# A change to a kernel

A Trainium2 kernel in Tile. Each change is traced through the code before it is run; then its result is given, and at the end why.

## The inputs

From the reference program:

~~~python
kernel_name = 'mk_conv_preact_d2_conv_nhwc256_9b78ad'
~~~

The reference program's inputs, by name, type and shape:

~~~text
x: float32 [32, 32, 64, 256]
L0_conv_z: float32 [32, 256, 16]
L0_conv_W1: float32 [16, 128]
L0_conv_b1: float32 [128]
L0_conv_g1: float32 [128]
L0_conv_be1: float32 [128]
L0_conv_W2: float32 [128, 12288]
L0_conv_b2: float32 [12288]
L0_conv_Wb1: float32 [16, 128]
L0_conv_bb1: float32 [128]
L0_conv_gb1: float32 [128]
L0_conv_beb1: float32 [128]
L0_conv_Wb2: float32 [128, 64]
L0_conv_bb2: float32 [64]
L1_conv_z: float32 [32, 256, 16]
L1_conv_W1: float32 [16, 128]
L1_conv_b1: float32 [128]
L1_conv_g1: float32 [128]
L1_conv_be1: float32 [128]
L1_conv_W2: float32 [128, 12288]
L1_conv_b2: float32 [12288]
L1_conv_Wb1: float32 [16, 128]
L1_conv_bb1: float32 [128]
L1_conv_gb1: float32 [128]
L1_conv_beb1: float32 [128]
L1_conv_Wb2: float32 [128, 64]
L1_conv_bb2: float32 [64]
~~~

## The kernel

This version passes the check below. Lines that stand in the diff are not repeated here, as marked.

~~~python
from contextlib import ExitStack
import concourse.bass as bass
import concourse.tile as tile
from concourse import mybir
from concourse.masks import make_identity
from concourse._compat import with_exitstack
FP = mybir.dt.float32
AF = mybir.ActivationFunctionType
ALU = mybir.AluOpType
AX = mybir.AxisListType
PSUM = bass.MemoryType.PSUM
DRAM = bass.MemoryType.DRAM
P = 128
# ... lines 14 to 47 stand in the diff
    hp = ctx.enter_context(tc.tile_pool(name="h", bufs=2))
# ... lines 49 to 80 stand in the diff
    for n, par in enumerate(layers):
        b2.append(const.tile([P, K, C], FP, name=f"b2_{n}"))
    def load_b2(n):
        nc.sync.dma_start(out=b2[n], in_=layers[n]["b2"])
    def load_hidden(i):
        h = hp.tile([P, 2, 2, M], FP, tag="hT", name="hT")
        nc.sync.dma_start(
            out=h.rearrange("p b a m -> p b (a m)"), in_=hd[i].rearrange("b p f -> p b f")
# ... lines 89 to 104 stand in the diff
        for r in (0, R):
            nc.sync.dma_start(
                out=t["wc"][r : r + A + 1], in_=par["wc"]
            )
        for name in ("vec", "Wb2"):
            shape = list(par[name].shape)
            t[name] = stage.tile(shape, FP, name=f"{name}_{n}")
            nc.sync.dma_start(out=t[name], in_=par[name])
        return t
    def center(stage, t, n):
        wc = t["wc"]
        m = stage.tile([R + A + 1, 2], FP, name=f"wm_{n}")
        nc.vector.tensor_reduce(m, wc, AX.X, ALU.add)
# ... lines 118 to 131 stand in the diff
            for k in range(NBLK // 2):
                for r in range(0, P, C):
                    for j in range(2):
                        rows = slice(j * R, j * R + A + 1)
                        nc.tensor.matmul(
                            self.p1[r : r + C, 2 * j + k],
                            self.zt[rows, k * P + r : k * P + r + C],
                            self.t["wc"][rows],
                            start=True,
                            stop=True,
                        )
            nc.scalar.activation(self.sq, self.p1.rearrange("p k n h -> p (k n) h"), AF.Square)
        def sums(self):
            self.var = self.stage.tile([P, NBLK * 2], FP, tag="var", name="var", bufs=3)
            w = P
            while w > 1:
                w //= 2
                to = self.sq[:, :, 0:w] if w > 1 else self.var[:, :, None]
                nc.gpsimd.tensor_tensor(to, self.sq[:, :, 0:w], self.sq[:, :, w : 2 * w], ALU.add)
        def root(self):
            nc.scalar.activation(self.var, self.var, AF.Sqrt, bias=eps, scale=1.0 / P)
# ... lines 153 to 164 stand in the diff
                    nc.tensor.transpose(p2[:, net, k * P : (k + 1) * P], hs[:, 2 * k + net, :], ident)
            for net in range(2):
                nc.scalar.activation(
                    self.ht[net],
                    p2[:, net, :],
                    AF.Relu,
                    bias=self.t["vec"][:, 2 * net + 1 : 2 * net + 2],
                    scale=self.t["vec"][:, 2 * net : 2 * net + 1],
                )
            nc.sync.dma_start(
                out=hd[self.i].rearrange("b p f -> p b f"),
# ... lines 176 to 195 stand in the diff
                    out=bd[self.i][b].rearrange("t o l -> o t l"),
                    in_=self.bs[b * C : (b + 1) * C].rearrange("p t a m -> p t (a m)"),
                )
# ... lines 199 to 234 stand in the diff
            small.append(load_small(stage, layers[1], 1))
            load(2)
# ... lines 237 to 248 stand in the diff
                            load_z(s // ZB + NZ)
                else:
                    if s - 1 in made:
# ... lines 252 to 345 stand in the diff
            u, h = divmod(v, NH)
            bts[v] = bp.tile([P, CH, LT], FP, tag="bt", name="bt")
            for t in range(NT):
                src = bd[u // 2][u % 2, t, h * CH : (h + 1) * CH, :]
                nc.sync.dma_start(
                    out=bts[v][t * S : (t + 1) * S],
                    in_=bass.AP(src.tensor, src.offset, [[0, S]] + list(src.ap)),
                )
        def add_bias(v):
            y = residual(v)
# ... lines 356 to 408 stand in the diff
            (k0, h0), (k1, h1) = (((1, even), (2, even)), ((0, odd), (1, odd)), ((2, odd), (0, even)))[kind]
            for k in range(OG):
                w = w2[:, o0 + k, :]
# ... lines 412 to 418 stand in the diff
            def add(rows, a):
                nc.vector.tensor_tensor(
                    place(rows, a),
                    pg[rows].rearrange("p o (t m) -> p t m o", t=NT),
                    b2[n][rows, kind, None, None, o0 : o0 + OG].to_broadcast(
                        [rows.stop - rows.start, NT, MT, OG]
                    ),
                    ALU.add,
                )
            def add_scalar(rows, a):
                for k in range(OG):
                    nc.scalar.activation(
                        place(rows, a)[:, :, :, k],
                        pg[rows, k].rearrange("p (t m) -> p t m", t=NT),
                        AF.Identity,
# ... lines 434 to 445 stand in the diff
                p0, p1 = q * EB // 2 - 1, (q + 1) * EB // 2
                for p in range(p0, p1 + 1):
                    n0, n1 = max(2 * p - 1, q * EB), min(2 * p + 3, (q + 1) * EB)
                    a = CH + p * F + (n0 - (2 * p - 1)) * CH
# ... lines 450 to 456 stand in the diff
                            skip_group_check=True,
                        )
# ... lines 459 to 473 stand in the diff
                load_bias(v + 1)
        def after(v):
            u, h = divmod(v, NH)
            store(v)
            if v + 2 < NH * U:
# ... lines 479 to 541 stand in the diff
    import numpy as np
    p = {k: np.asarray(inputs[f"L{n}_conv_{k}"]) for k in (
        "z", "W1", "b1", "g1", "be1", "W2", "b2", "Wb1", "bb1", "gb1", "beb1", "Wb2", "bb2"
    )}
# ... lines 546 to 553 stand in the diff
        "vec": np.stack(
            [p["g1"], p["be1"], p["gb1"], p["beb1"], np.concatenate([p["bb2"], p["bb2"]])], 1
        ),
        "W2": p["W2"].reshape(h, c, c, K).transpose(0, 2, 3, 1).reshape(h, c, K * c),
        "b2": np.stack([np.concatenate([b2[i], b2[j]]) for i, j in ((1, 2), (0, 1), (2, 0))], 1),
        "Wb2": p["Wb2"],
    }
# ... lines 561 to 571 stand in the diff
    nc = bacc.Bacc("TRN2", target_bir_lowering=False, num_devices=1, dynamic_dma_scratch_size=1024)
    ap = {
        n: nc.dram_tensor(f"in_{n}_dram", a.shape, mybir.dt.from_np(a.dtype), kind="ExternalInput").ap()
        for n, a in arrays.items()
    }
# ... lines 577 to 583 stand in the diff
    arrays = {
        f"L{n}_conv_{k}": np.ascontiguousarray(a)
        for n in range(2)
        for k, a in _parameters(inputs, n).items()
    }
    return arrays | _orders(np.asarray(inputs["x"]))
# ... lines 590 to 597 stand in the diff
    nc = _program(arrays)
    r = run(nc, [{f"in_{n}_dram": a for n, a in arrays.items()}], core_ids=[0])
    return _result(r.results[0]["out_0_dram"])
~~~

## The check

Each version is built for the chip and then run in the instruction-level simulator with its race detector on. The run must end, and the outputs must be finite and agree with the reference within bounds. A version can fail by a data race, a semaphore race, a deadlock, NaN or inf, wrong values, a read of memory that it has not written, or a refusal by the build. The simulator fills memory that was never written with NaN and refuses most reads of bytes that still belong to an earlier tile. Tile gives a tile its slot at its first write; tiles of one tag take their slots in the order in which the code first writes them, while other ready work may be reordered; a deadlock over slots is found when the kernel is built.

## Change 1, to the kernel above

~~~diff
--- before.py
+++ after.py
@@ -14,34 +14,40 @@
 K = 3
 G = 32
 NT = 4
+NQ = 4
 NH = 2
 OG = 8
 EPS = 1e-5
 PARAMS = ("z", "wc", "vec", "W2", "b2", "Wb2")
 @with_exitstack
-def conv_layers(ctx: ExitStack, tc: tile.TileContext, xs: bass.AP, xp: bass.AP, layers: list, out: bass.AP):
+def conv_layers(
+    ctx: ExitStack, tc: tile.TileContext, xs: bass.AP, xp: bass.AP, xg: bass.AP, layers: list, out: bass.AP
+):
     nc = tc.nc
-    B, _, M, S = xp.shape
-    SH, C, L = S // 2, P // 2, 2 * M
+    UL, _, _, MH, S = xp.shape
+    MT = MH - 2
+    C, LT = P // 2, 2 * MT
+    L, M = NQ * LT, NT * MT
+    BG = UL // NQ
     A = layers[0]["z"].shape[0]
     E = L // G
-    LT = L // NT
-    MT = M // NT
     CH = C // NH
     EB = 512 // CH
     NB = LT // EB
-    GT = G // NT
+    GT = G // NQ
     F = 4 * CH
     WT = CH + MT * F + CH
     NL = len(layers)
-    U = NL * B
-    SV = 4
-    BLK = 2 * L
+    U = NL * UL
+    BLK = 2 * 2 * M
     NBLK = BLK // P
     NZ = 3
     ZB = 2
     R = 32
     RING = 3
+    GE = C * E
+    N1 = BG * GE
+    LAND = 4
     assert 2 * C == P and NT * S == P and M == P and BLK == 512 and EB == 2 * E
     const = ctx.enter_context(tc.tile_pool(name="const", bufs=1))
     big = ctx.enter_context(tc.tile_pool(name="big", bufs=1))
@@ -49,32 +55,41 @@
     dram = ctx.enter_context(tc.tile_pool(name="dram", bufs=1, space=DRAM))
     ps_g = ctx.enter_context(tc.tile_pool(name="ps_g", bufs=3, space=PSUM))
     ps_c = ctx.enter_context(tc.tile_pool(name="ps_c", bufs=2, space=PSUM))
-    x1 = [dram.tile([NH, P, CH * LT], FP, name=f"x1_{b}") for b in range(B)]
-    x1p = [dram.tile([P, S, M], FP, name=f"x1p_{b}") for b in range(B)]
-    hd = [dram.tile([2, P, L], FP, name=f"hd_{i}") for i in range(U // 2)]
+    x1 = [dram.tile([NH, P, CH * LT], FP, name=f"x1_{u}") for u in range(UL)]
+    x1p = [dram.tile([P, S, NQ * MT], FP, name=f"x1p_{b}") for b in range(BG * NT)]
+    hd = [dram.tile([2, P, 2 * M], FP, name=f"hd_{i}") for i in range(U // 2)]
     bd = [dram.tile([2, NT, C, LT], FP, name=f"bd_{i}") for i in range(U // 2)]
     w2 = big.tile([P, C, K * C], FP, name="w2t")
-    xn = big.tile([P, 2, M + 2, S], FP, name="xn")
-    room = big.tile([P, SH * L + RING * CH * LT], FP, name="room")
-    xt = room[:, 0 : S * M].rearrange("p (k s m) -> p k s m", k=2, m=M)
-    xq = room[:, 0 : S * M].rearrange("p (k m s) -> p k m s", k=2, s=S)
-    ys = room[:, S * M :].rearrange("p (r o l) -> p r o l", r=RING, l=LT)
+    xn = big.tile([P, 2, NT, MH, S], FP, name="xn")
+    half = NT // 2 * MH * S
+    raw = big.tile([P, half], FP, name="raw")
+    land = big.tile([P, half], FP, name="land")
+    ring = big.tile([P, RING * CH * LT], FP, name="ring")
+    ys = ring.rearrange("p (r o l) -> p r o l", r=RING, l=LT)
+    wall = big.tile([P, NT, WT], FP, name="wall")
     hs = {}
-    wall = big.tile([P, NT, WT], FP, name="wall")
     gmean = const.tile([P, G, S], FP, name="gmean")
     rstd = const.tile([P, G, S], FP, name="rstd")
-    parts = const.tile([P, GT, B, NH, 6], FP, name="parts")
-    first_parts = parts.rearrange("p g b h f -> p (g b h f)")[:, 0 : GT * B * 6]
-    first_parts = first_parts.rearrange("p (g b h f) -> p g b h f", g=GT, h=1, f=6)
-    prep = const.tile([P, 6, GT], FP, name="prep")
+    parts = const.tile([P, 2, GT, BG, NH, 6], FP, name="parts")
+    GF = (11, 7, 7, 7)
+    first_parts = const.tile([P, GF[0], BG, 6], FP, name="first_parts")
+    prep = const.tile([P, 4 * G], FP, name="prep")
     ident = const.tile([P, P], FP, name="ident")
     make_identity(nc, ident)
     ones = const.tile([P, P], FP, name="ones")
     nc.vector.memset(ones, 1.0)
     eps = const.tile([P, 1], FP, name="eps")
     nc.vector.memset(eps, EPS)
+    same = const.tile([P, NT, S], FP, name="same")
+    nc.vector.tensor_reduce(same[:, 0], ident.rearrange("p (t s) -> p s t", t=NT), AX.X, ALU.add)
+    nc.vector.tensor_scalar(same[:, 0], same[:, 0], 1.0 / NT, None, ALU.mult)
+    for t in range(1, NT):
+        nc.vector.tensor_copy(same[:, t], same[:, 0])
     def at(tile_ap, dims):
         return bass.AP(tile_ap.tensor, tile_ap.offset, [tile_ap.ap[0]] + dims)
+    def place_of(u):
+        n, r = divmod(u, UL)
+        return (n, *divmod(r, BG))
     def load_w2(n, o0, o1):
         nc.sync.dma_start(out=w2[:, o0:o1, :], in_=layers[n]["W2"][:, o0:o1, :])
     b2 = []
@@ -89,16 +104,26 @@
         )
         for b in range(2):
             hs[2 * i + b] = h[:, b]
-    def load_pairs(u, k):
-        if u < B:
-            nc.sync.dma_start(out=xq[:, k], in_=xp[u][:, k * M // 2 : (k + 1) * M // 2, :])
-        else:
-            nc.sync.dma_start(out=xt[:, k], in_=x1p[u - B][:, k * SH : (k + 1) * SH, :])
+    def by_slot(buf):
+        return buf.rearrange("p (t j s) -> p t j s", t=NT // 2, s=S)
+    def by_sample(buf):
+        return buf.rearrange("p (t s j) -> p t s j", t=NT // 2, s=S)
+    def load_half(u, k, buf=None):
+        buf = raw if buf is None else buf
+        n, q, bg = place_of(u)
+        if n == 0:
+            nc.sync.dma_start(out=by_slot(buf), in_=xp[u][:, k * NT // 2 : (k + 1) * NT // 2])
+            return
+        j0, j1 = int(q == 0), MH - int(q == NQ - 1)
+        for t in range(NT // 2):
+            src = x1p[bg * NT + k * NT // 2 + t]
+            m0 = q * MT - 1
+            nc.sync.dma_start(out=by_sample(buf)[:, t, :, j0:j1], in_=src[:, :, m0 + j0 : m0 + j1])
     def residual(v):
         return ys[:, v % RING]
     def load_residual(v):
         u, h = divmod(v, NH)
-        nc.sync.dma_start(out=residual(v), in_=xs[:, v] if u < B else x1[u - B][h])
+        nc.sync.dma_start(out=residual(v), in_=xs[:, v] if u < UL else x1[u - UL][h])
     def load_small(stage, par, n):
         t = {"wc": stage.tile([R + A + 1, 2, P], FP, name=f"wc_{n}")}
         nc.gpsimd.memset(t["wc"], 0.0)
@@ -118,14 +143,16 @@
         nc.vector.tensor_scalar(m, m, -1.0 / P, None, ALU.mult)
         nc.vector.tensor_tensor(wc, wc, m[:, :, None].to_broadcast([R + A + 1, 2, P]), ALU.add)
     class Hidden:
-        def __init__(self, stage, zts, small, i):
-            self.stage, self.i, self.t = stage, i, small[i // (B // 2)]
+        def __init__(self, stage, zts, small, spare, i):
+            self.stage, self.i, self.t = stage, i, small[i // (UL // 2)]
             self.zt = zts[i // ZB % NZ][:, i % ZB * 2 * P : (i % ZB + 1) * 2 * P]
-            flat = xn.rearrange("p b m s -> p (b m s)")
+            flat = xn[:, 1].rearrange("p t j s -> p (t j s)")
             w = 2 * NBLK * P
             self.sq = flat[:, i % 2 * w : (i % 2 + 1) * w].rearrange("p (n h) -> p n h", h=P)
-            self.ht = [flat[:, (4 + j) * BLK : (5 + j) * BLK] for j in (i % 6, 6 + i % 2)]
-            self.bs = flat[:, 6 * w + i % 8 * L : 6 * w + (i % 8 + 1) * L]
+            first = flat[:, 2 * w + i % 3 * BLK : 2 * w + (i % 3 + 1) * BLK]
+            self.ht = [first, spare[i % 2]]
+            r = 2 * w + 3 * BLK + i % 3 * BLK // 2
+            self.bs = flat[:, r : r + BLK // 2]
             self.bs = self.bs.rearrange("p (t a m) -> p t a m", t=NT, a=2)
         def project(self):
             self.p1 = ps_g.tile([P, NBLK, 2, P], FP, tag="pg", name="p1")
@@ -153,12 +180,8 @@
         def scale(self):
             nc.vector.reciprocal(self.var, self.var)
             hs, p1 = self.sq, self.p1.rearrange("p k n h -> p (k n) h")
-            n = NBLK
-            nc.vector.tensor_tensor(
-                hs[:, 0:n], p1[:, 0:n], self.var[:, 0:n, None].to_broadcast([P, n, P]), ALU.mult
-            )
-            for k in range(n, 2 * NBLK):
-                nc.scalar.activation(hs[:, k], p1[:, k], AF.Copy, scale=self.var[:, k : k + 1])
+            n = 2 * NBLK
+            nc.vector.tensor_tensor(hs, p1, self.var[:, :, None].to_broadcast([P, n, P]), ALU.mult)
             p2 = ps_g.tile([P, 2, BLK], FP, tag="pg", name="p2")
             for k in range(NBLK):
                 for net in range(2):
@@ -176,20 +199,22 @@
                 in_=self.ht[0].rearrange("p (b f) -> p b f", b=2),
             )
         def bias(self):
-            p3 = ps_c.tile([P, L], FP, tag="pc", name="p3")
+            n = 2 * M
+            p3 = ps_c.tile([P, n], FP, tag="pc", name="p3")
             for b in range(2):
                 nc.tensor.matmul(
                     p3[b * C : (b + 1) * C],
                     self.t["Wb2"],
-                    self.ht[1][:, b * L : (b + 1) * L],
+                    self.ht[1][:, b * n : (b + 1) * n],
                     start=True,
                     stop=True,
                 )
-            nc.scalar.activation(
+            nc.vector.tensor_scalar(
                 self.bs,
                 p3.rearrange("p (a t m) -> p t a m", a=2, t=NT),
-                AF.Identity,
-                bias=self.t["vec"][:, 4:5],
+                self.t["vec"][:, 4:5],
+                None,
+                ALU.add,
             )
             for b in range(2):
                 nc.sync.dma_start(
@@ -199,36 +224,99 @@
     def bn_stats(out, y, g):
         e = E // 2
         nc.vector.bn_stats(out, y.rearrange("p o (a m) -> p o a m", a=2)[:, :, :, g * e : (g + 1) * e])
-    def first_phase(first_weights):
-        NQ = NH * B // SV
-        w = SV * CH * LT
-        places = [r.rearrange("p t w -> p (t w)") for r in [wall]]
-        places = [places[0][:, 0:w], places[0][:, w : 2 * w], room[:, 0:w]]
-        places = [places[q % 3] for q in range(NQ - 1)] + [xn.rearrange("p b m s -> p (b m s)")[:, 0:w]]
-        xv = [r.rearrange("p (v o l) -> p v o l", v=SV, l=LT) for r in places]
-        xu = [r.rearrange("p (u c l) -> p u c l", c=C, l=LT) for r in places]
-        def load(q, step=SV):
-            for j in range(0, SV, step):
-                nc.sync.dma_start(
-                    out=xv[q][:, j : j + step], in_=xs[:, q * SV + j : q * SV + j + step]
+    class Spread:
+        def __init__(self, st, g0):
+            self.g0, self.n = g0, st.shape[1]
+            st = st.rearrange("p g (x two f) -> p g (x two) f", two=2, f=3)
+            self.means, self.squares = st[:, :, :, 1], st[:, :, :, 2]
+            self.m, self.v, self.d = (prep[:, k * G + g0 : k * G + g0 + self.n] for k in range(3))
+            self.steps = [self.merge, self.mean, self.around, self.variance, self.root]
+            self.steps += [self.expand, self.spread, self.keep]
+        def next(self):
+            if self.steps:
+                self.steps.pop(0)()
+        def merge(self):
+            means, squares = self.means, self.squares
+            shape = [P, self.n, means.shape[2]]
+            m, v, d = self.m, self.v, self.d
+            nc.vector.tensor_reduce(m, means, AX.X, ALU.add)
+            nc.vector.tensor_scalar(m, m, 1.0 / shape[2], None, ALU.mult)
+            nc.vector.tensor_reduce(v, squares, AX.X, ALU.add)
+            nc.vector.tensor_tensor(means, means, m[:, :, None].to_broadcast(shape), ALU.subtract)
+            nc.vector.tensor_tensor(means, means, means, ALU.mult)
+            nc.vector.tensor_reduce(d, means, AX.X, ALU.add)
+            nc.vector.tensor_scalar(v, v, 1.0 / N1, None, ALU.mult)
+            nc.vector.scalar_tensor_tensor(v, d, 1.0 / shape[2], v, ALU.mult, ALU.add)
+        def over(self, x):
+            ps = ps_c.tile([P, G], FP, tag="pc", name="over")
+            nc.tensor.matmul(
+                ps[:, 0 : self.n], same.rearrange("p t s -> p (t s)"), x, start=True, stop=True
+            )
+            return ps[:, 0 : self.n]
+        def mean(self):
+            self.ps = self.over(self.m)
+        def around(self):
+            m, v, d = self.m, self.v, self.d
+            nc.vector.tensor_tensor(d, self.ps, m, ALU.subtract)
+            nc.vector.tensor_tensor(m, m, d, ALU.add)
+            nc.vector.tensor_tensor(d, d, d, ALU.mult)
+            nc.vector.tensor_tensor(v, v, d, ALU.add)
+        def variance(self):
+            self.ps = self.over(self.v)
+        def root(self):
+            nc.scalar.activation(self.v, self.ps, AF.Sqrt, bias=eps)
+        def expand(self):
+            nc.vector.reciprocal(self.v, self.v)
+            shape = [P, self.n, S]
+            for to, x in ((gmean, self.m), (rstd, self.v)):
+                nc.vector.tensor_tensor(
+                    to[:, self.g0 : self.g0 + self.n],
+                    same[:, 0:1].to_broadcast(shape),
+                    x[:, :, None].to_broadcast(shape),
+                    ALU.mult,
                 )
-        def work(stage):
+        def spread(self):
+            self.to = []
+            for to in (gmean, rstd):
+                ps = ps_c.tile([P, 512 // S, S], FP, tag="pc", name="spread")
+                gs = slice(self.g0, self.g0 + self.n)
+                nc.tensor.matmul(ps[:, 0 : self.n], ones, to[:, gs], start=True, stop=True)
+                self.to.append((to[:, gs], ps[:, 0 : self.n]))
+        def keep(self):
+            for to, ps in self.to:
+                nc.scalar.copy(to, ps)
+    def first_stats():
+        return first_parts.rearrange("p g b f -> p g (b f)")
+    def first_phase(first_weights, starting):
+        n0 = GF[0]
+        w = n0 * GE
+        flat = wall.rearrange("p t w -> p (t w)")
+        places = [flat[:, 0:w], flat[:, w : 2 * w], ring[:, 0:w]]
+        order = (0, 1, 2, 0, 1, 2, 0, 2)
+        xv = [places[order[q]].rearrange("p (g x) -> p g x", x=GE) for q in range(BG)]
+        def load(q, step=n0):
+            for g in range(0, n0, step):
+                g1 = min(g + step, n0)
+                nc.sync.dma_start(out=xv[q][:, g:g1], in_=xg[:, q, g:g1])
+        with tc.tile_pool(name="stage", bufs=1) as stage:
             zts = []
             for j in range(NZ):
                 zts.append(stage.tile([R + A + 1, ZB * BLK // 2], FP, name=f"zt_{j}"))
                 nc.gpsimd.memset(zts[j], 1.0)
             def load_z(b):
                 if b * ZB < U // 2:
-                    n, i = divmod(b * ZB, B // 2)
+                    n, i = divmod(b * ZB, UL // 2)
                     z = layers[n]["z"][:, i * BLK : (i + ZB) * BLK].rearrange("a (k j f) -> a k j f", k=ZB, j=2)
                     for j in range(2):
                         nc.sync.dma_start(
                             out=zts[b % NZ][j * R : j * R + A].rearrange("a (k f) -> a k f", k=ZB),
                             in_=z[:, :, j],
                         )
+            spare = [ring[:, w : w + BLK], stage.tile([P, BLK], FP, name="ht")]
+            assert w + BLK <= RING * CH * LT
             small = [load_small(stage, layers[0], 0)]
             load_z(0)
-            load(0, 1)
+            load(0, 3)
             for j in range(1, NZ):
                 load_z(j)
             load(1)
@@ -237,12 +325,12 @@
             for n in range(NL):
                 load_b2(n)
             made = {}
-            def step(s, half):
-                if half == 0:
+            def step(s, part):
+                if part == 0:
                     if s - 1 in made:
                         made[s - 1].root()
                     if s < U // 2:
-                        made[s] = Hidden(stage, zts, small, s)
+                        made[s] = Hidden(stage, zts, small, spare, s)
                         made[s].project()
                         made[s].sums()
                         if s % ZB == ZB - 1:
@@ -252,94 +340,42 @@
                         made[s - 1].scale()
                     if s - 2 in made:
                         made.pop(s - 2).bias()
-            SQ = SV // NH * GT
-            first, last = 1, (NQ - 3) * SQ
             n = U + 4
-            when = {first + k * (last - first) // n: k for k in range(n)}
-            for i in range(NQ * SQ):
-                if i in (0, first + n):
-                    k = int(i > 0)
-                    center(stage, small[k], k)
-                if i in when:
-                    step(*divmod(when[i], 2))
-                if i == (NQ - 2) * SQ:
-                    first_weights()
-                if i == (NQ - 1) * SQ:
-                    batches(first_parts, B - SV // NH)
-                u, g = divmod(i, GT)
-                q, j = divmod(u, SV // NH)
-                bn_stats(first_parts[:, g, u, 0, :], xu[q][:, j], g)
-                if i % SQ < SQ - 1:
-                    continue
-                if q + 3 < NQ:
-                    load(q + 3)
-                if q == NQ - 9:
-                    load_w2(0, 0, CH)
-                if q == NQ - 6:
-                    for j in range(2):
-                        load_hidden(j)
-                if q == NQ - 2:
-                    for k in range(2):
-                        load_pairs(0, k)
-                    load_w2(0, CH, C)
-                    for v in range(2):
-                        load_residual(v)
-        with tc.tile_pool(name="stage", bufs=1) as stage:
-            work(stage)
-    def halves(parts, u0, u1):
-        st = parts[:, :, u0:u1].rearrange("p g b h (two f) -> p g (b h two) f", two=2)
-        return st[:, :, :, 1], st[:, :, :, 2], [P, GT, st.shape[2]]
-    def batches(parts, u1):
-        means, squares, shape = halves(parts, 0, u1)
-        n = shape[2]
-        m, v, d = prep[:, 0], prep[:, 1], prep[:, 2]
-        nc.vector.tensor_reduce(m, means, AX.X, ALU.add)
-        nc.vector.tensor_scalar(m, m, 1.0 / n, None, ALU.mult)
-        nc.vector.tensor_reduce(v, squares, AX.X, ALU.add)
-        nc.vector.tensor_tensor(means, means, m[:, :, None].to_broadcast(shape), ALU.subtract)
-        nc.vector.tensor_tensor(means, means, means, ALU.mult)
-        nc.vector.tensor_reduce(d, means, AX.X, ALU.add)
-        nc.vector.tensor_scalar(v, v, 1.0 / (u1 * C * E), None, ALU.mult)
-        nc.vector.scalar_tensor_tensor(v, d, 1.0 / n, v, ALU.mult, ALU.add)
-    def last_batches(parts, u0):
-        n = 2 * parts.shape[3] * B
-        means, squares, shape = halves(parts, u0, B)
-        m, v, s, w, d = (prep[:, k] for k in (0, 1, 3, 4, 5))
-        nc.vector.tensor_tensor(means, means, m[:, :, None].to_broadcast(shape), ALU.subtract)
-        nc.vector.tensor_reduce(s, means, AX.X, ALU.add)
-        nc.vector.tensor_tensor(means, means, means, ALU.mult)
-        nc.vector.tensor_reduce(d, means, AX.X, ALU.add)
-        nc.vector.tensor_reduce(w, squares, AX.X, ALU.add)
-        nc.vector.tensor_scalar(v, v, u0 / B, None, ALU.mult)
-        nc.vector.scalar_tensor_tensor(v, d, 1.0 / n, v, ALU.mult, ALU.add)
-        nc.vector.scalar_tensor_tensor(v, w, 1.0 / (B * C * E), v, ALU.mult, ALU.add)
-        nc.vector.scalar_tensor_tensor(m, s, 1.0 / n, m, ALU.mult, ALU.add)
-        nc.vector.scalar_tensor_tensor(d, s, -1.0 / n / n, s, ALU.mult, ALU.mult)
-        nc.vector.tensor_tensor(v, v, d, ALU.add)
-    def diagonals():
-        m, v = prep[:, 0], prep[:, 1]
-        nc.scalar.activation(v, v, AF.Sqrt, bias=eps)
-        nc.vector.reciprocal(v, v)
-        one = ident.rearrange("p (t s) -> p t s", t=NT)
-        shape = [P, NT, GT, S]
-        for g in range(GT):
-            nc.scalar.activation(
-                gmean.rearrange("p (t g) s -> p t g s", t=NT)[:, :, g], one, AF.Copy, scale=m[:, g : g + 1]
-            )
-        nc.vector.tensor_tensor(
-            rstd.rearrange("p (t g) s -> p t g s", t=NT),
-            one[:, :, None, :].to_broadcast(shape),
-            v[:, None, :, None].to_broadcast(shape),
-            ALU.mult,
-        )
-    def spread(steps, w):
-        for to, step in zip((gmean, rstd), steps):
-            ps = ps_g.tile([P, G, S], FP, tag="pg", name="spread")
-            for g in [b + k for b in (0, G // 2) for k in range(0, G // 2, step)]:
-                gs = slice(g, min(g + step, g // (G // 2) * G // 2 + G // 2))
-                for r in range(0, P, w):
-                    nc.tensor.matmul(ps[r : r + w, gs], ones[:, r : r + w], to[:, gs], start=True, stop=True)
-            nc.scalar.copy(to, ps)
+            last = 50
+            total = BG * n0
+            done = 0
+            spread = Spread(first_stats(), 0)
+            for i in range(n):
+                if i in (0, 20):
+                    center(stage, small[i // 20], i // 20)
+                step(*divmod(i, 2))
+                while done < min(total, (i + 1) * total // last):
+                    q, g = divmod(done, n0)
+                    nc.vector.bn_stats(first_parts[:, g, q], xv[q][:, g])
+                    done += 1
+                    if g < n0 - 1:
+                        continue
+                    if q + 3 < BG:
+                        load(q + 3)
+                    if q == 2:
+                        load_w2(0, 0, CH)
+                    if q == 4:
+                        for j in range(2):
+                            load_hidden(j)
+                        load_half(0, 0)
+                        load_half(0, 1, land)
+                    if q == BG - 2:
+                        load_w2(0, CH, C)
+                    if q == BG - 1:
+                        for v in range(2):
+                            load_residual(v)
+                if done == total:
+                    spread.next()
+                    if len(spread.steps) == 1:
+                        spread.next()
+                first_weights(i - 44)
+                if not spread.steps:
+                    starting(i - last - 7)
     with tc.manual_schedule():
         bts = {}
         def load_bias(v):
@@ -356,53 +392,59 @@
             nc.gpsimd.tensor_tensor(y, y, bts.pop(v), ALU.add)
         def store(v):
             u, h = divmod(v, NH)
-            to = x1[u][h] if u < B else out[:, v - NH * B]
+            to = x1[u][h] if u < UL else out[:, v - NH * UL]
             nc.sync.dma_start(out=to, in_=residual(v))
         def store_pairs(v, some):
             u, h = divmod(v, NH)
-            if not 0 <= u < B:
+            if u >= UL:
                 return
+            _, q, bg = place_of(u)
             for k in some:
                 t, a = divmod(k, 2)
                 nc.sync.dma_start(
-                    out=x1p[u][
-                        a * C + h * CH : a * C + (h + 1) * CH, :, t * MT : (t + 1) * MT
+                    out=x1p[bg * NT + t][
+                        a * C + h * CH : a * C + (h + 1) * CH, :, q * MT : (q + 1) * MT
                     ].rearrange("o s m -> s o m"),
                     in_=residual(v)[t * S : (t + 1) * S, :, a * MT : (a + 1) * MT],
                 )
-        def normalize(u, k):
-            if u < B:
-                gs, ss = slice(k * G // 2, (k + 1) * G // 2), slice(0, S)
-                o = xn[:, u % 2, 1 : M + 1].rearrange("p (g e) s -> p g e s", g=G)[:, gs]
-                i = xq[:, k].rearrange("p (g e) s -> p g e s", e=E // 2)
+        def edges(u):
+            _, q, bg = place_of(u)
+            if bg < 2:
+                for j, at_edge in ((0, q == 0), (MH - 1, q == NQ - 1)):
+                    if at_edge:
+                        nc.gpsimd.memset(xn[:, u % 2, :, j], 0.0)
+        def normalize_inner(eng, u, buf, t, g0, g1):
+            n, q, _ = place_of(u)
+            e = E // 2
+            j = slice(1 + g0 * e, 1 + g1 * e)
+            k = t % (NT // 2)
+            tables = [x[:, q * GT + g0 : q * GT + g1] for x in (gmean, rstd)]
+            o = xn[:, u % 2, t, j].rearrange("p (g e) s -> p g e s", e=e)
+            if n == 0:
+                i = by_slot(buf)[:, k, j].rearrange("p (g e) s -> p g e s", e=e)
+                tables = [x[:, :, None, :] for x in tables]
             else:
-                gs, ss = slice(0, G), slice(k * SH, (k + 1) * SH)
-                o = xn[:, u % 2, 1 : M + 1, ss].rearrange("p (g e) s -> p s g e", g=G)
-                i = xt[:, k].rearrange("p s (g e) -> p s g e", g=G)
-            for st, op in ((gmean, ALU.subtract), (rstd, ALU.mult)):
-                b = st[:, gs, ss]
-                b = b[:, :, None, :] if u < B else b.rearrange("p g s -> p s g")[:, :, :, None]
-                nc.gpsimd.tensor_tensor(o, i, b.to_broadcast(list(o.shape)), op)
+                o = o.rearrange("p g e s -> p s g e")
+                i = by_sample(buf)[:, k, :, j].rearrange("p s (g e) -> p s g e", e=e)
+                tables = [x.rearrange("p g s -> p s g")[:, :, :, None] for x in tables]
+            for b, op in zip(tables, (ALU.subtract, ALU.mult)):
+                eng.tensor_tensor(o, i, b.to_broadcast(list(o.shape)), op)
                 i = o
-        def normalize_first(u, stage, eng):
-            x = (
-                xq.rearrange("p k m s -> p (k m) s")
-                if u < B
-                else xt.rearrange("p k s m -> p m (k s)")
-            )
-            x = x.rearrange("p (g e) s -> p g e s", g=G)
-            to = xn[:, u % 2, 1 : M + 1].rearrange("p (g e) s -> p g e s", g=G)
-            g0, g1 = ((-1, 3), (3, 5), (5, 7))[stage]
-            for t in range(NT):
-                gs = slice(max(t * GT + g0, 0), t * GT + g1 + int(t == NT - 1 and g1 == GT - 1))
-                o, i = to[:, gs], x[:, gs]
-                for st, op in ((gmean, ALU.subtract), (rstd, ALU.mult)):
-                    eng.tensor_tensor(o, i, st[:, gs, None, :].to_broadcast(list(o.shape)), op)
-                    i = o
-            if stage == 2:
-                for k in range(2):
-                    load_pairs(u + 1, k)
-                next_pairs(u + 1, 0)
+        def normalize_edges(eng, u, k, buf):
+            n, q, _ = place_of(u)
+            ts = slice(k * NT // 2, (k + 1) * NT // 2)
+            j = slice(0 if q else MH - 1, MH if q < NQ - 1 else 1, MH - 1)
+            g = slice(q * GT - 1 if q else GT, min((q + 1) * GT + 1, G) if q < NQ - 1 else q * GT, GT + 1)
+            o = xn[:, u % 2, ts, j]
+            i = by_slot(buf)[:, :, j] if n == 0 else by_sample(buf)[:, :, :, j].rearrange("p t s j -> p t j s")
+            for x, op in ((gmean, ALU.subtract), (rstd, ALU.mult)):
+                eng.tensor_tensor(o, i, x[:, None, g].to_broadcast(list(o.shape)), op)
+                i = o
+        def normalize(u, k, buf=None):
+            buf = raw if buf is None else buf
+            for t in range(k * NT // 2, (k + 1) * NT // 2):
+                normalize_inner(nc.gpsimd, u, buf, t, 0, GT)
+            normalize_edges(nc.gpsimd, u, k, buf)
         def make(h, kind, o0):
             pg = ps_g.tile([P, OG, M], FP, tag="pg", name="pg")
             even, odd = h[:, 0, :], h[:, 1, :]
@@ -412,7 +454,7 @@
                 nc.tensor.matmul(pg[0:C, k, :], w[:, k0 * C : (k0 + 1) * C], h0, start=True, stop=True)
                 nc.tensor.matmul(pg[C:P, k, :], w[:, k1 * C : (k1 + 1) * C], h1, start=True, stop=True)
             return pg
-        def take(pg, n, kind, o0, scalar=False):
+        def take(pg, n, kind, o0):
             def place(rows, a):
                 a += o0 % CH
                 return at(wall[rows, 0, a : a + 1], [[WT, NT], [F, MT], [1, OG]])
@@ -434,12 +476,13 @@
                         bias=b2[n][rows, kind, o0 + k : o0 + k + 1],
                     )
             if kind < 2:
-                (add_scalar if scalar else add)(slice(0, P), CH + (1 + kind) * CH)
+                add(slice(0, P), CH + (1 + kind) * CH)
             else:
-                (add_scalar if scalar else add)(slice(0, C), CH + F)
+                add(slice(0, C), CH + F)
                 add_scalar(slice(C, P), 0)
         def products(v):
             u, h = divmod(v, NH)
+            n, quarter, bg = place_of(u)
             y = residual(v)
             for q in range(NB):
                 pc = ps_c.tile([P, EB, CH], FP, tag="pc", name="pc")
@@ -450,7 +493,7 @@
                     for t in range(NT):
                         nc.tensor.matmul(
                             pc[t * S : (t + 1) * S, n0 - q * EB : n1 - q * EB, :],
-                            xn[:, u % 2, t * MT + p + 1, :],
+                            xn[:, u % 2, t, p + 1, :],
                             wall[:, t, a : a + (n1 - n0) * CH],
                             start=(p == p0),
                             stop=(p == p1),
@@ -459,15 +502,18 @@
                 eb = EB // 2
                 part = y.rearrange("p o (a m) -> p o a m", a=2)[:, :, :, q * eb : (q + 1) * eb]
                 nc.vector.tensor_tensor(part, pc.rearrange("p (m a) o -> p o a m", a=2), part, ALU.add)
-                if u < B:
+                if n == 0:
                     for g in range(2 * q, 2 * q + 2):
-                        bn_stats(parts[:, g, u, h, :], y, g)
-        def next_pairs(w, k):
-            if w >= U:
+                        bn_stats(parts[:, quarter % 2, g, bg, h, :], y, g)
+        def next_half(u, k):
+            if u >= U:
                 return
-            normalize(w, k)
-            if w + 1 < U:
-                load_pairs(w + 1, k)
+            if k == 0:
+                edges(u)
+            normalize(u, k)
+            u, k = (u, 1) if k == 0 else (u + 1, 0)
+            if u < U:
+                load_half(u, k)
         def next_bias(v):
             add_bias(v)
             if v + 1 < NH * U:
@@ -479,63 +525,97 @@
                 load_residual(v + 2)
             if h == 1 and u % 2 == 1 and u + 3 < U:
                 load_hidden((u + 3) // 2)
-            if v + 1 == NH * B:
-                store_pairs(v, range(8))
-                last_batches(parts, B - 1)
-                diagonals()
-                return
             store_pairs(v, range(2))
-            w, k = (u + 1, 1) if h == 0 else (u + 2, 0)
-            if w != B:
-                next_pairs(w, k)
+            next_half(*((u + 1, 1) if h == 0 else (u + 2, 0)))
             store_pairs(v, range(2, 3))
             if v + 1 < NH * U:
                 next_bias(v + 1)
-            if v + 2 == NH * B:
-                next_bias(v + 2)
             store_pairs(v, range(3, 8))
-            if v + 1 == NH * (B - 1):
-                batches(parts, B - 1)
         starts = range(0, CH, OG)
         order = [(kind, o) for o in starts for kind in (2, 0, 1)]
-        def weights(v, k, scalar=False, between=None):
+        def weights(v, k, between=None):
             u, h = divmod(v, NH)
-            n = u // B
+            n = u // UL
             kind, o = order[k]
             o0 = h * CH + o
             pg = make(hs[u], kind, o0)
             if between:
                 between()
-            take(pg, n, kind, o0, scalar)
-            if kind == 1 and u % B == B - 1 and n + 1 < NL:
+            take(pg, n, kind, o0)
+            if kind == 1 and u % UL == UL - 1 and n + 1 < NL:
                 load_w2(n + 1, o0, o0 + OG)
-        def first_weights():
-            nc.gpsimd.memset(at(wall[C:P, 0, CH + F : CH + F + 1], [[WT, NT], [F, MT], [1, CH]]), 0.0)
-            nc.gpsimd.memset(at(wall[0:C, 0, 0:1], [[WT, NT], [F, MT], [1, CH]]), 0.0)
-            for k in range(len(order)):
-                weights(0, k, True)
-        first_phase(first_weights)
+        def first_weights(i):
+            if i == 0:
+                nc.gpsimd.memset(at(wall[C:P, 0, CH + F : CH + F + 1], [[WT, NT], [F, MT], [1, CH]]), 0.0)
+                nc.gpsimd.memset(at(wall[0:C, 0, 0:1], [[WT, NT], [F, MT], [1, CH]]), 0.0)
+            k, r = divmod(i, 2)
+            if r == 0 and 0 <= k < len(order):
+                weights(0, k)
+        def starting(i):
+            e = ((0, 3), (3, 5), (5, 8))
+            bufs = (raw, land)
+            if i == 0:
+                edges(0)
+            if 0 <= i < 3:
+                for t in range(NT):
+                    normalize_inner(nc.vector, 0, bufs[t // 2], t, *e[i])
+            if i == 2:
+                for k in range(2):
+                    normalize_edges(nc.vector, 0, k, bufs[k])
+                load_half(1, 0)
+        pieces = [(j, bg, g) for j in range(1, 4) for bg in range(BG) for g in range(GF[j])]
+        lands = [land[:, k * GE : (k + 1) * GE] for k in range(LAND)]
+        firsts = [sum(GF[:j]) for j in range(4)]
+        def load_piece(i):
+            if i < len(pieces):
+                j, bg, g = pieces[i]
+                nc.sync.dma_start(out=lands[i % LAND], in_=xg[:, bg, firsts[j] + g])
+        counts = {"piece": 0}
+        spreads = []
+        def piece():
+            i = counts["piece"]
+            counts["piece"] += 1
+            load_piece(i + LAND - 1)
+            j, bg, g = pieces[i]
+            nc.vector.bn_stats(first_parts[:, g, bg], lands[i % LAND])
+            if i + 1 == len(pieces) or pieces[i + 1][0] != j:
+                spreads.append(Spread(first_stats()[:, 0 : GF[j]], firsts[j]))
+        first_phase(first_weights, starting)
         bp = ctx.enter_context(tc.tile_pool(name="bias", bufs=1))
-        for j in range(2):
-            nc.gpsimd.memset(xn[:, j, 0 : M + 2 : M + 1, :], 0.0)
         load_bias(0)
         next_bias(0)
-        last_batches(first_parts, B - SV // NH)
-        diagonals()
-        spread((16, 8), P)
-        for stage in range(3):
-            normalize_first(0, stage, nc.vector)
+        edges(1)
+        normalize(1, 0)
+        load_half(1, 1)
+        for i in range(LAND - 1):
+            load_piece(i)
+        kept = {}
         for v in range(1, NH * U):
+            u, h = divmod(v, NH)
+            n, q, bg = place_of(u)
+            limit = sum(GF[j] * BG for j in range(1, q + 2 if n == 0 else 4) if j < 4)
             for k in range(len(order)):
-                weights(v, k, False, (lambda: products(v - 1)) if k == 0 else None)
+                weights(v, k, (lambda: products(v - 1)) if k == 0 else None)
                 if k == 0:
                     after(v - 1)
-                if v == NH * B and k == 3:
-                    spread((4, 6), C)
-                    for stage in range(2):
-                        normalize_first(B, stage, nc.gpsimd)
-            if v == NH * B:
-                normalize_first(B, 2, nc.vector)
+                if k % 2 == 1 and k < 10 and counts["piece"] < limit:
+                    piece()
+                if h == 0 and k == 0:
+                    if bg == 1 and (q if n == 0 else NQ) and u < UL + BG:
+                        j = (u // BG) - 1
+                        kept[j] = Spread(
+                            parts[:, j % 2].rearrange("p g b h f -> p g (b h f)"), j * GT
+                        )
+                    if bg == 3 and u // BG - 2 in kept:
+                        spreads.append(kept.pop(u // BG - 2))
+                if k == 2:
+                    active, left = None, 0
+                    if spreads:
+                        active = spreads.pop(0)
+                    elif kept and len(kept[max(kept)].steps) > 3:
+                        active, left = kept[max(kept)], 3
+                if k % 2 == 0 and k > 0 and active and len(active.steps) > left:
+                    active.next()
         products(NH * U - 1)
         after(NH * U - 1)
 def _parameters(inputs, n):
@@ -546,8 +626,9 @@
     b, l, a = p["z"].shape
     h, c = p["Wb2"].shape
     b2 = p["b2"].reshape(c, c, K).transpose(2, 0, 1)
+    z = p["z"].reshape(b // NT, NT, NQ, l // NQ // 2, 2, a).transpose(5, 2, 0, 4, 1, 3)
     return {
-        "z": p["z"].reshape(b, l // 2, 2, a).transpose(3, 0, 2, 1).reshape(a, b * l),
+        "z": z.reshape(a, b * l),
         "wc": np.stack(
             [np.concatenate([p["W1"], p["b1"][None]]), np.concatenate([p["Wb1"], p["bb1"][None]])], 1
         ),
@@ -561,11 +642,16 @@
 def _orders(x):
     import numpy as np
     s, b, c, l = x.shape
-    xs = x.reshape(s, b, NH, c // NH, NT, l // NT // 2, 2).transpose(4, 0, 1, 2, 3, 6, 5)
-    xp = x.reshape(s, b, c, l // 2, 2).transpose(1, 4, 2, 3, 0)
+    bg, lt = b // NT, l // NQ
+    xs = x.reshape(s, bg, NT, NH, c // NH, NQ, lt // 2, 2).transpose(2, 0, 5, 1, 3, 4, 7, 6)
+    pairs = np.pad(x.reshape(s, bg, NT, c, l // 2, 2), [(0, 0)] * 4 + [(1, 1), (0, 0)])
+    parts = [pairs[..., q * lt // 2 : (q + 1) * lt // 2 + 2, :] for q in range(NQ)]
+    xp = np.stack(parts).transpose(0, 2, 6, 4, 3, 5, 1)
+    xg = x.reshape(s, bg, NT, c, G, l // G).transpose(2, 0, 1, 4, 3, 5)
     return {
-        "xs": np.ascontiguousarray(xs).reshape(P, b * NH, c // NH, l // NT),
-        "xp": np.ascontiguousarray(xp).reshape(b, P, l // 2, s),
+        "xs": np.ascontiguousarray(xs).reshape(P, NQ * bg * NH, c // NH, lt),
+        "xp": np.ascontiguousarray(xp).reshape(NQ * bg, P, NT, lt // 2 + 2, s),
+        "xg": np.ascontiguousarray(xg).reshape(P, bg, G, c * l // G),
     }
 def _program(arrays):
     import concourse.bacc as bacc
@@ -577,7 +663,7 @@
     out = nc.dram_tensor("out_0_dram", arrays["xs"].shape, FP, kind="ExternalOutput").ap()
     with tile.TileContext(nc) as tc:
         layers = [{p: ap[f"L{n}_conv_{p}"] for p in PARAMS} for n in range(2)]
-        conv_layers(tc, ap["xs"], ap["xp"], layers, out)
+        conv_layers(tc, ap["xs"], ap["xp"], ap["xg"], layers, out)
     return nc
 def _arrays(inputs):
     import numpy as np
@@ -590,8 +676,9 @@
 def _result(y):
     import numpy as np
     _, v, ch, lt = y.shape
-    y = y.reshape(NT, P // NT, v // NH, NH * ch, 2, lt // 2).transpose(1, 2, 3, 0, 5, 4)
-    return np.ascontiguousarray(y).reshape(P // NT, v // NH, NH * ch, NT * lt)
+    s, bg = P // NT, v // NH // NQ
+    y = y.reshape(NT, s, NQ, bg, NH, ch, 2, lt // 2).transpose(1, 3, 0, 4, 5, 2, 7, 6)
+    return np.ascontiguousarray(y).reshape(s, bg * NT, NH * ch, NQ * lt)
 def kernel(**inputs):
     from concourse.bass_utils import run_bass_kernel_spmd as run
     arrays = _arrays(inputs)
~~~

### Trace

1. The diff in order.
 - Header and sizes: a unit becomes one quarter of the length for NT=4 batches. The 8-entry `order` in `first_phase` and `n = U + 4`, with calls at `i - 44`, fix BG=8, UL=32, U=64. Also MT=32, MH=34, LT=64, L=256, M=128, E=8, GT=8, CH=32, GE=512, GF=(11,7,7,7).
 - Buffers: `room` is split into `raw`, `land` and `ring`. `xn` gains halo rows per `t`. `parts` is doubled and shrunk, `first_parts` becomes its own tile, `prep` grows, and `same` is new.
 - `load_half` replaces `load_pairs`. `Hidden` takes scratch from `xn[:, 1]` and `spare`.
 - `Spread` replaces `batches`, `last_batches`, `diagonals` and `spread`, as eight queued steps.
 - `first_phase` covers only groups 0..10. The other 21 groups go through `piece()` in the main loop.
 - `normalize_inner`, `normalize_edges`, `edges`, `next_half`, `weights`, `starting` and the host layouts change.

2. Space in bytes per partition.
 - big: w2 49152, xn 34816, raw 8704, land 8704, ring 24576, wall 66560, total 192512.
 - const: gmean and rstd 8192, parts 6144, first_parts 2112, prep, ident, ones and same 2048, eps 32, b2 1536, total 20064.
 - hp: 4096. Running sum: 216672.
 - stage: zt 6144, ht 2048, wc 2048, vec 64, Wb2 512, wm 64, var 96, total 10976, giving 227648.
 - The limit is roughly 229376 less the 1024 scratch requested, about 228,200. It fits by about 500. Later `bt` (8192) replaces stage and gives 224864.

3. Does the `Hidden` scratch fit? `xn[:, 1]` has 4*34*32 = 4352 floats. `sq` takes 2*1024, `first` ends at 3584, and `bs` ends at 3584+768 = 4352. Exact. `spare[0]` is ring 5632..6144 of 6144. Closed by `assert w + BLK <= RING * CH * LT`.

4. Halo indices. `normalize_edges` at q=0 takes j=slice(33,34,33) and g=slice(8,9,9), one each. At q=1, j is {0,33} and g=slice(7,17,9)={7,16}. At q=3, j is {0} and g={23}. `products` reads `p + 1` from 0 to 33. Sound; the outer edges are zeroed by `edges`.

5. First-phase loads. `order = (0, 1, 2, 0, 1, 2, 0, 2)` and `if q + 3 < BG: load(q + 3)`. After the last group of q=4 the code issues load(7), into place 2. load(5) also went into place 2, after q=2. Are q=5's `bn_stats` traced before load(7)? `q` moves from 4 to 5 only after load(7) is issued. So the stats for bg=5 read the x of bg=7. This is synchronised but holds the wrong contents: groups 0..10 get a slightly wrong mean and variance. The replaced share is 1/8, so for random input the shift is a few thousandths; whether that exceeds the bound is not shown.

6. First-phase timing. `done` reaches 88 at i=49 (50*88//50). `Spread` runs one step per i from 49. After seven pops, at i=55, the `len(spread.steps) == 1` clause runs the eighth. `starting(i - 57)` begins at i=57 with groups 0..10 written, and unit 0 needs 0..8. `first_weights(0)` comes at i=44 with done=79 ≥ 77, so the wall regions are free. The last weights call is at i=66 < 68. Closed.

7. Who writes `gmean` and `rstd` for groups 11..31? Only `Spread.expand` and then `keep` write them. The queue is `[merge, mean, around, variance, root]` then `[expand, spread, keep]`, eight steps. The first five write only `prep`, PSUM and the stats.

8. Running `piece()` by hand. It runs at odd k<10, five per v (k=1,3,5,7,9). Part j=1 has 8*7 = 56 pieces. v=1..11 take 55. The 56th runs at v=12, k=1 and appends `Spread(..., 11)` to `spreads`. The limit for q=0 is 56, so pieces stop there.

9. Draining at v=12. At k=2, `active = spreads.pop(0)` with left=0. `active.next()` runs when `k % 2 == 0 and k > 0`, so at k=2,4,6,8,10, since `len(order)` is 12. Five steps run: merge, mean, around, variance, root. Three remain.

10. Is the object resumed at v=13? At k=2 the line `active, left = None, 0` drops it. `spreads` is empty, because nothing appends it again. `kept` is empty too, since its creation needs `(q if n == 0 else NQ)` nonzero and q is 0. So this object's `expand`, `spread` and `keep` never run for groups 11..17. The two-part scheme with left=3 exists only for `kept` objects, which are re-appended at `bg == 3`.

11. Could another writer fill those groups before their first read? `spread` in `first_phase` covers 0..10. `kept[0]` is made only at u=9 and covers groups 0..7; later ones come later still. The piece spreads for j=2 and j=3 lose their last three steps in the same way. None writes 11..15 in time.

12. First reader. At v=14, k=0, `after(13)` has u=6, h=1 and calls `next_half(8, 0)`. Unit 8 has q=1, so `normalize_inner` takes `x[:, q * GT + g0 : q * GT + g1]`, which is `gmean[:, 8:16]`. Groups 11..15 hold the fill value NaN; `const` has bufs=1 and each tile its own name, so no earlier tile owned the bytes. The GpSimd subtract writes NaN into `xn[:, 0]`. The matmuls of unit 8 spread it over the PSUM sums, and the add into `y` carries it to x1 and the layer 1 stats.

13. Remaining places. `land` pieces take 4*512 = 2048 of 2176 floats and start after unit 0 is normalised. `load_half(1, 1)` follows `normalize(1, 0)` on `raw`, in order under the dependency tracking. PSUM outputs of `over` and `spread` stay within a bank (at most 11*32 = 352 fp32), inside the one-bank rule of the Trainium skill's PSUM page. No second build fault appears.

14. Weighing. Step 10 is certain on every schedule: three steps are dropped, and unit 8 consumes scale tables nobody wrote. Step 5 is also certain, but small and finite. Its effect may reach an output bound only after the run, whereas the NaN is met on the way. An unwritten read is the cause, and the NaN fill makes it visible as NaN in the normalised data. The forecast is NaN, with a reported unwritten read as the nearest alternative.

Verdict before the run: it produces NaN or inf (chance of passing: 4 in 100).

### Result

The version read memory that it had not written, or went out of bounds.

~~~text
RuntimeError: Attempt to read data for sbuf tensor gmean_206 (id: 12) accessed memory that's partially uninitialized
~~~

## Trying a fix

Step 10 found it: the unwritten part of `gmean_206` is groups 11..15, which unit 8 reads because `expand` and `keep` were dropped. The object must be queued again for its last three steps. Step 5's early `load(7)` is mended too.

~~~diff
--- before.py
+++ after.py
@@ -356,6 +356,8 @@
                     if g < n0 - 1:
                         continue
-                    if q + 3 < BG:
+                    if q + 3 < BG - 1:
                         load(q + 3)
+                    if q == BG - 3:
+                        load(BG - 1)
                     if q == 2:
                         load_w2(0, 0, CH)
@@ -613,4 +615,6 @@
                     if spreads:
                         active = spreads.pop(0)
+                        if len(active.steps) > 5:
+                            spreads.insert(0, active)
                     elif kept and len(kept[max(kept)].steps) > 3:
                         active, left = kept[max(kept)], 3
~~~

The three remaining steps now run at v=13, 28 and 44, before units 8, 16 and 24 are normalised at v=14, 30 and 46. Both PSUM tiles of `spread` are consumed at k=6, before the next `products`. `load(7)` now follows the statistics of q=5 and precedes those of q=7. No space is added. A pass is expected; the risk is a layout or race fault that the first error hid. Chance of passing: 88 in 100.

The patched version passed the check.

The run confirms both hunks together, not on a chip; neither was tested alone. The second cures the fault at v=13, and at v=28 and 44 for the later parts. The `load(7)` hunk removes step 5's overwrite; the run does not prove it was needed to pass. "the unwritten part of `gmean_206` is groups 11..15" is too narrow: at v=14 groups 11..31 were all unwritten.

## Why change 1 failed

Most reads need bytes that an earlier instruction has written; the check and its message give this rule, and ordering cannot stand in for a missing write. Before the change, `spread` filled all G groups of both tables in one call before `normalize_first`, so no step could be dropped. A chip would be harmed too, since unit 8 would be normalized with whatever bytes lay there (not run).

The trace in hindsight. The cause was reached, but the outcome named was not the one reported: the trace predicted NaN, and the simulator refused the read itself. Steps 8 to 12 decided it; the counts in steps 8 to 10 hold on recount: 55 pieces by v=11, five slots, three steps left.

Step 14 is false where it says "The forecast is NaN". The true outcome is the refused read, which step 14 kept as the nearest alternative. The NaN spread described in step 12 was not reached.

Step 5 stands on the code: `load(7)` goes to place 2 before the stats of q=5. The patched version mends it. The space sum of step 2 and the timing of step 6 recount correctly, and the build did succeed.

To carry over. When work is split into a queue of steps driven by loop guards, count the slots each holder gets against the queue's length, and find who re-appends an unfinished object before its result is first read.
